# A change to a kernel

A Trainium2 kernel in Tile for eight cores. Each change is traced through the code before it is run; then its result is given, and at the end why.

## The inputs

From the reference program:

~~~python
kernel_name = 'mk_decoder_postln_d1_seqx_r8_105677'
~~~

The reference program's inputs, by name, type and shape, before any split over the cores:

~~~text
x: bfloat16 [32, 128, 128]
ctx_1024: bfloat16 [32, 128, 128]
L0_attn_wq: bfloat16 [16, 128, 8]
L0_attn_bq: bfloat16 [16, 1, 8]
L0_attn_wk: bfloat16 [16, 128, 8]
L0_attn_bk: bfloat16 [16, 1, 8]
L0_attn_wv: bfloat16 [16, 128, 8]
L0_attn_bv: bfloat16 [16, 1, 8]
L0_attn_wo: bfloat16 [128, 128]
L0_attn_bo: bfloat16 [128]
L0_xattn_Wk: bfloat16 [8, 8]
L0_xattn_Wq: bfloat16 [8, 8]
L0_xattn_Wv: bfloat16 [8, 8]
L0_xattn_Wo: bfloat16 [128, 128]
L0_ffn_W1: bfloat16 [512, 128]
L0_ffn_b1: bfloat16 [512]
L0_ffn_W2: bfloat16 [128, 512]
L0_ffn_b2: bfloat16 [128]
~~~

## The kernel

This version passes the check below.

~~~python
import numpy as np
import ml_dtypes
from concourse import mybir
import concourse.bass as bass
from concourse.libnrt import PhysicalAddress, get_dma_mask_from_physical, logical_to_physical_core_id
BF = mybir.dt.bfloat16
F32 = mybir.dt.float32
F16 = mybir.dt.float16
ACT = mybir.ActivationFunctionType
ALU = mybir.AluOpType
AX = mybir.AxisListType
SQ8 = float(1.0 / np.sqrt(8.0))
EPS = 1e-5
def input_shard_spec():
    s = ("core_a", "core_b", "hbm")
    return {"x": (s, None, None), "ctx_1024": (s, None, None)}
def _consts():
    p = np.arange(128)
    ident = np.eye(128, dtype=np.float32)
    blk = ((p[:, None] // 8) == (p[None, :] // 8)).astype(np.float32)
    mask4 = (((p[:, None] // 8) % 4) == np.arange(4)[None, :]).astype(np.float32)
    cb = np.concatenate([ident, blk], axis=1).astype(ml_dtypes.bfloat16)
    cf = np.concatenate([ident, mask4], axis=1).astype(np.float32)
    return cb, cf
def kernel(tc, ins, outs):
    nc = tc.nc
    x, ctx = ins["x"], ins["ctx_1024"]
    out = outs[0]
    cb_np, cf_np = _consts()
    cb_d = nc.inline_tensor(cb_np, name="cb_tab")
    cf_d = nc.inline_tensor(cf_np, name="cf_tab")
    from contextlib import ExitStack
    es = ExitStack()
    cst = es.enter_context(tc.sbuf_pool(name="cst", bufs=1))
    wk2 = es.enter_context(tc.sbuf_pool(name="wk2", bufs=2))
    wk4 = es.enter_context(tc.sbuf_pool(name="wk4", bufs=4))
    ps_s = es.enter_context(tc.psum_pool(name="ps_s", bufs=3))
    ps_m = es.enter_context(tc.psum_pool(name="ps_m", bufs=1))
    def T(shape, dt, name):
        return cst.tile(shape, dt, name=name)
    x_sb = T([128, 4, 128], BF, "x_sb")
    ctx_sb = T([128, 4, 128], BF, "ctx_sb")
    blk_sb = T([128, 128], BF, "blk_sb")
    idf_sb = T([128, 128], F32, "idf_sb")
    mask4 = T([128, 4], F32, "mask4")
    wq_sb = T([128, 16, 8], BF, "wq_sb")
    wk_sb = T([128, 16, 8], BF, "wk_sb")
    w16 = T([16, 2, 128, 8], BF, "w16")
    wv_sb = T([128, 16, 8], BF, "wv_sb")
    bv_sb = T([128, 128], BF, "bv_sb")
    wo_sb = T([128, 128], BF, "wo_sb")
    xwo_sb = T([128, 128], BF, "xwo_sb")
    xw8 = T([8, 3, 8], BF, "xw8")
    w1_sb = T([128, 4, 128], BF, "w1_sb")
    b1_sb = T([128, 4], BF, "b1_sb")
    w2_sb = T([128, 512], BF, "w2_sb")
    b2_sb = T([128, 128], BF, "b2_sb")
    rows = T([128, 3, 128], BF, "rows")
    E0 = T([128, 512], BF, "E0")
    idb_t = T([128, 128], BF, "idb")
    idb = idb_t[:]
    idf = idf_sb[:]
    blk = blk_sb[:]
    PE_, ACT_, DVE_, POOL_, SP_ = (mybir.EngineType.PE, mybir.EngineType.Activation, mybir.EngineType.DVE,
                                   mybir.EngineType.Pool, mybir.EngineType.SP)
    def psb(shape, dt, name):
        return ps_s.tile(shape, dt, name=name, tag="s")
    M = [ps_m.tile([128, 512], F32, name=f"M{i}") for i in range(2)]
    def bfv(i, lo, n):
        return M[i][:, lo:lo + n // 2].bitcast(BF)
    ms = tc.manual_schedule(engines={PE_, ACT_, DVE_})
    ms.__enter__()
    ms2 = tc.manual_schedule(engines={POOL_, SP_})
    ms2.__enter__()
    nc.vector.memset(rows[:], 0.0)
    xr = x[:, :, :].rearrange("b t d -> t b d")
    nc.sync.dma_start(x_sb[:, 0:1, :], xr[:, 0:1, :])
    nc.sync.dma_start(w16[:, 0], ins["L0_attn_wq"][:, :, :])
    nc.sync.dma_start(w16[:, 1], ins["L0_attn_wk"][:, :, :])
    for i, nm in enumerate(("L0_attn_bq", "L0_attn_bk")):
        nc.sync.dma_start(rows[0:1, i, :], ins[nm][:, :, :].rearrange("h o e -> o (h e)"))
    nc.sync.dma_start(x_sb[:, 1:4, :], xr[:, 1:4, :])
    nc.sync.dma_start(wv_sb[:], ins["L0_attn_wv"][:, :, :].rearrange("h d e -> d h e"))
    nc.sync.dma_start(bv_sb[:], ins["L0_attn_bv"][:, :, :].rearrange("h o e -> (h o e)").partition_broadcast(128))
    nc.sync.dma_start(wo_sb[:], ins["L0_attn_wo"][:, :])
    nc.sync.dma_start(rows[0:1, 2, :], ins["L0_attn_bo"][:].unsqueeze(0))
    nc.sync.dma_start(xw8[:, 0, :], ins["L0_xattn_Wk"][:, :])
    nc.sync.dma_start(xw8[:, 1, :], ins["L0_xattn_Wq"][:, :])
    nc.sync.dma_start(xw8[:, 2, :], ins["L0_xattn_Wv"][:, :])
    nc.sync.dma_start(ctx_sb[:], ctx[:, :, :].rearrange("b t d -> t b d"))
    nc.sync.dma_start(blk_sb[:], cb_d[:, 128:256])
    nc.sync.dma_start(xwo_sb[:], ins["L0_xattn_Wo"][:, :])
    nc.sync.dma_start(w1_sb[:], ins["L0_ffn_W1"][:, :].rearrange("(c p) d -> p c d", p=128))
    nc.sync.dma_start(w2_sb[:], ins["L0_ffn_W2"][:, :])
    nc.sync.dma_start(idf_sb[:], cf_d[:, 0:128])
    nc.sync.dma_start(b1_sb[:], ins["L0_ffn_b1"][:].rearrange("(c p) -> p c", p=128))
    nc.sync.dma_start(b2_sb[:], ins["L0_ffn_b2"][:].partition_broadcast(128))
    warm = T([128, 1], F32, "warm")
    nc.vector.memset(warm[:], 0.0)
    nc.vector.memset(E0[:], 0.0)
    nc.vector.memset(E0[0:1, 0:384], 1.0)
    wdump = T([128, 1], F32, "wdump")
    nc.scalar.activation(wdump[:], warm[:], ACT.Exp)
    nc.gpsimd.memset(idb, 0.0)
    nc.gpsimd.affine_select(out=idb, in_=idb, compare_op=ALU.not_equal, fill=1.0, base=0,
                            pattern=[[-1, 128]], channel_multiplier=1)
    nhalf = T([128, 4], F32, "nhalf")
    nc.gpsimd.memset(nhalf[:], -0.5)
    eps4 = T([128, 4], F32, "eps4")
    nc.gpsimd.memset(eps4[:], EPS)
    V9 = T([128, 4, 16, 9], BF, "V9")
    C9 = T([128, 4, 16, 9], BF, "C9")
    nc.gpsimd.memset(V9[:, :, :, 8:9], 1.0)
    nc.gpsimd.memset(C9[:, :, :, 8:9], 1.0)
    ally = [T([128, 8, 256], BF, f"ally{j}") for j in range(2)]
    r127 = T([2, 128], F32, "r127")
    nc.gpsimd.memset(r127[:], 1.0 / 127.0)
    neg = T([128, 512], F16, "neg")
    nc.gpsimd.memset(neg[:], -1536.0)
    c1536 = T([128, 1], F32, "c1536")
    nc.gpsimd.memset(c1536[:], 1536.0)
    c0255 = T([128, 2], F32, "c0255")
    nc.gpsimd.memset(c0255[:, 0:1], 0.0)
    nc.gpsimd.memset(c0255[:, 1:2], 255.0)
    wq2 = wq_sb[:].rearrange("p h e -> p (h e)")
    wk2_ = wk_sb[:].rearrange("p h e -> p (h e)")
    wv2 = wv_sb[:].rearrange("p h e -> p (h e)")
    xT = T([128, 512], BF, "xT")
    Qm = T([128, 4, 512], BF, "Qm")
    QT = T([128, 256], BF, "QT")
    KT = T([128, 512], BF, "KT")
    woT = T([128, 128], BF, "woT")
    uwq = psb([128, 8, 16], BF, "uwq")
    uwk = psb([128, 8, 16], BF, "uwk")
    uc = psb([128, 2, 512], F32, "uc")
    def filler(t, n, w=512):
        for _ in range(n):
            nc.tensor.matmul(t[:, 0:w], E0[:, 384:512], E0[:, 0:w], start=True, stop=True)
    filler(uc[:, 0, :], 2)
    b0 = slice(0, 128)
    b1 = slice(128, 256)
    b13 = slice(128, 512)
    nc.tensor.transpose(bfv(0, 0, 128), x_sb[:, 0, :], idb)
    for i, uw in enumerate((uwq, uwk)):
        for e in range(8):
            nc.tensor.transpose(uw[:, e, :], w16[:, i, :, e], idb[0:16, 0:16])
    filler(uc[:, 0, :], 1)
    ua = psb([128, 128], F32, "ua")
    ub = psb([128, 128], F32, "ub")
    nc.vector.tensor_reduce(mask4[:], idb.rearrange("p (g j e) -> p j g e", g=4, j=4), AX.XY, ALU.add)
    nc.vector.tensor_copy(xT[:, b0], bfv(0, 0, 128))
    nc.vector.tensor_copy(wq_sb[:], uwq[:].rearrange("d e h -> d h e"))
    nc.scalar.activation(wk_sb[:], uwk[:].rearrange("d e h -> d h e"), ACT.Copy)
    nc.tensor.matmul(ua[:], wq2, xT[:, b0], start=True, stop=False)
    nc.tensor.matmul(ua[:], rows[:, 0, :], E0[:, b0], start=False, stop=True)
    nc.tensor.matmul(ub[:], wk2_, xT[:, b0], start=True, stop=False)
    nc.tensor.matmul(ub[:], rows[:, 1, :], E0[:, b0], start=False, stop=True)
    def qmask(o, src):
        nc.vector.tensor_tensor(o, src.unsqueeze(1).to_broadcast([128, 4, 128]),
                                mask4[:].unsqueeze(2).to_broadcast([128, 4, 128]), ALU.mult)
    qmask(Qm[:, :, b0], ua[:])
    nc.scalar.activation(KT[:, b0], ub[:], ACT.Copy)
    for b in range(1, 4):
        nc.tensor.transpose(bfv(1, 0, 384)[:, 128 * (b - 1):128 * b], x_sb[:, b, :], idb)
    nc.vector.tensor_copy(xT[:, b13], bfv(1, 0, 384))
    KKm = T([128, 4, 512], BF, "KKm")
    x1 = T([128, 4, 128], BF, "x1")
    x1T = T([128, 4, 128], BF, "x1T")
    x2 = T([128, 4, 128], F32, "x2")
    stat = T([128, 2, 3], F32, "stat")
    wo2T = T([128, 128], BF, "wo2T")
    PT, units, On, OT, Ysb, rd, mv, rs = {}, {}, {}, {}, {}, {}, {}, {}
    def S(k):
        n, u = k // 2, k % 2
        t = units[k] = psb([128, 2, 4, 128], F32, "sc")
        bs = slice(128 * (n % 4), 128 * (n % 4) + 128)
        if n < 4:
            for g in (2 * u, 2 * u + 1):
                r = slice(32 * g, 32 * g + 32)
                nc.tensor.matmul(t[:, g % 2], KT[r, bs], Qm[r, :, bs], start=True, stop=True, tile_position=(32 * g, 0))
        else:
            for j in range(4):
                for g in (2 * u, 2 * u + 1):
                    r = slice(32 * g, 32 * g + 32)
                    nc.tensor.matmul(t[:, g % 2, j, :], KKm[r, j, bs], x1T[r, n - 4, :], start=True, stop=True,
                                     tile_position=(32 * g, 0))
    def Ex(k):
        n, u = k // 2, k % 2
        if u == 0:
            PT[n] = wk4.tile([128, 2, 8, 128], BF, name="PT", tag="PT")
        nc.scalar.activation(PT[n][:, u].rearrange("p h q -> p (h q)"),
                             units[k][:].rearrange("p a h q -> p (a h q)"), ACT.Exp, scale=SQ8)
    def AV(n, hs=range(16)):
        Vn = V9 if n < 4 else C9
        for h in hs:
            nc.tensor.matmul(M[0][:, 9 * h:9 * h + 9], PT[n][:, h // 8, h % 8, :], Vn[:, n % 4, h, :],
                             start=True, stop=True)
    O = M[0][:, 0:144].rearrange("p (h e) -> p h e", e=9)
    rdall = T([128, 8, 16], F32, "rdall")
    def recip(n):
        nc.vector.reciprocal(rdall[:, n, :], O[:, :, 8])
    def omul(n):
        On[n] = wk2.tile([128, 16, 8], BF, name="On", tag="On")
        nc.vector.tensor_tensor(On[n][:], O[:, :, 0:8], rdall[:, n, :].unsqueeze(2).to_broadcast([128, 16, 8]), ALU.mult)
    def OTt(n):
        nc.tensor.transpose(bfv(1, 320, 128), On[n][:].rearrange("p h e -> p (h e)"), idb)
    def OTc(n):
        OT[n] = wk2.tile([128, 128], BF, name="OT", tag="OT")
        nc.vector.tensor_copy(OT[n][:], bfv(1, 320, 128))
    def Yp(n):
        return M[1][:, 128 * (n % 2):128 * (n % 2) + 128]
    def WO(n):
        Y = Yp(n)
        if n < 4:
            nc.tensor.matmul(Y, E0[:, 0:128], rows[:, 2, :], start=True, stop=False)
            nc.tensor.matmul(Y, xT[:, 128 * n:128 * n + 128], idb, start=False, stop=False)
            nc.tensor.matmul(Y, OT[n][:], woT[:], start=False, stop=True)
        elif n < 7:
            nc.tensor.matmul(Y, OT[n][:], wo2T[:], start=True, stop=True)
        else:
            nc.tensor.matmul(Y, x1T[:, n - 4, :], idb, start=True, stop=False)
            nc.tensor.matmul(Y, OT[n][:], wo2T[:], start=False, stop=True)
    Yv = {}
    def yadd(n):
        if n == 7:
            Yv[n] = Yp(n)
        elif n < 4:
            Ysb[n] = wk2.tile([128, 128], F32, name="Ysb", tag="Ysb")
            nc.vector.tensor_copy(Ysb[n][:], Yp(n))
            Yv[n] = Ysb[n][:]
        else:
            Ysb[n] = wk2.tile([128, 128], F32, name="Ysb", tag="Ysb")
            nc.vector.tensor_tensor(Ysb[n][:], Yp(n), x1[:, n - 4, :], ALU.add)
            Yv[n] = Ysb[n][:]
    sts, ves, mms = {}, {}, {}
    def bns(n):
        sts[n] = wk2.tile([128, 6], F32, name="st", tag="st")
        nc.vector.bn_stats(sts[n][:], Yv[n])
    def bna(n):
        mv[n] = wk2.tile([128, 2], F32, name="mv", tag="mv")
        nc.vector.bn_aggr(mv[n][:], sts[n][:])
    def vep(n):
        rs[n] = wk2.tile([128, 1], F32, name="rs", tag="rs")
        ve = wk2.tile([128, 1], F32, name="ve", tag="ve")
        nc.vector.tensor_scalar(ve[:], mv[n][:, 1:2], EPS, None, ALU.add)
        nc.gpsimd.tensor_tensor(rs[n][:], ve[:], nhalf[:, 0:1], ALU.pow)
    def lnorm(n):
        if n < 4:
            nc.vector.tensor_scalar(x1[:, n, :], Yv[n], mv[n][:, 0:1], rs[n][:, 0:1], ALU.subtract, ALU.mult)
        else:
            eng = nc.gpsimd if n < 7 else nc.vector
            eng.tensor_scalar(x2[:, n - 4, :], Yv[n], mv[n][:, 0:1], rs[n][:, 0:1], ALU.subtract, ALU.mult)
    def mmx(n):
        mms[n] = wk2.tile([128, 2], F32, name="mm", tag="mm")
        nc.vector.tensor_reduce(mms[n][:, 0:1], Yv[n], AX.X, ALU.max)
        nc.vector.tensor_reduce(mms[n][:, 1:2], Yv[n], AX.X, ALU.min)
    def stt(n):
        nc.vector.tensor_scalar(stat[:, :, 2], mms[n][:], mv[n][:, 0:1], rs[n][:, 0:1], ALU.subtract, ALU.mult)
    def xTt(n):
        nc.tensor.transpose(bfv(1, 256, 128), x1[:, n, :], idb)
    def xTc(n):
        nc.vector.tensor_copy(x1T[:, n, :], bfv(1, 256, 128))
    def rest_qk():
        nc.tensor.matmul(M[1][:, 0:384], wk2_, xT[:, b13], start=True, stop=False)
        nc.tensor.matmul(M[1][:, 0:384], rows[:, 1, :], E0[:, 0:384], start=False, stop=True)
        nc.tensor.matmul(M[0][:, 0:384], wq2, xT[:, b13], start=True, stop=False)
        nc.tensor.matmul(M[0][:, 0:384], rows[:, 0, :], E0[:, 0:384], start=False, stop=True)
        nc.vector.tensor_copy(KT[:, b13], M[1][:, 0:384])
        qmask(Qm[:, :, b1], M[0][:, 0:128])
    def q_side():
        nc.vector.tensor_copy(QT[:], M[0][:, 128:384])
    def q_mask(b):
        for j in range(4):
            nc.gpsimd.tensor_scalar(Qm[:, j, 128 * b:128 * b + 128], QT[:, 128 * b - 256:128 * b - 128],
                                    mask4[:, j:j + 1], 0.0, ALU.mult, ALU.add)
    def v_side_pe():
        for b in range(4):
            nc.tensor.matmul(M[1][:, 128 * b:128 * b + 128], xT[:, 128 * b:128 * b + 128], wv2, start=True, stop=True)
    def v_side():
        nc.vector.tensor_tensor(V9[:, :, :, 0:8], M[1][:].rearrange("p (b h e) -> p b h e", b=4, e=8),
                                bv_sb[:].rearrange("p (h e) -> p h e", e=8).unsqueeze(1).to_broadcast([128, 4, 16, 8]),
                                ALU.add)
    def wo_side():
        nc.tensor.transpose(bfv(0, 0, 128), wo_sb[:], idb)
        nc.vector.tensor_copy(woT[:], bfv(0, 0, 128))
    cT = T([128, 512], BF, "cT")
    w8 = T([8, 3, 16, 8], BF, "w8")
    id8 = T([8, 16, 8], BF, "id8")
    BDM2 = T([128, 2, 128], BF, "BDM2")
    BDM, BDv = BDM2[:, 0, :], BDM2[:, 1, :]
    KKT = T([128, 512], BF, "KKT")
    xwoT = T([128, 128], BF, "xwoT")
    r2 = lambda ap: ap.rearrange("p h e -> p (h e)")
    bc = lambda ap, n: ap.unsqueeze(1).to_broadcast([8, n, 8])
    def c_side_pool():
        nc.gpsimd.tensor_copy(id8[:], bc(idb[0:8, 0:8], 16))
        for i in range(3):
            nc.gpsimd.tensor_copy(w8[:, i], bc(xw8[:, i, :], 16))
    def c9_pool():
        for b in range(4):
            nc.gpsimd.tensor_copy(C9[:, b, :, 0:8], ctx_sb[:, b, :].rearrange("p (h e) -> p h e", e=8))
    def c_side():
        cu = psb([128, 2, 512], F32, "cu")
        cub = cu[:, 0, 0:256].bitcast(BF)
        for b in range(4):
            nc.tensor.transpose(cub[:, 128 * b:128 * b + 128], ctx_sb[:, b, :], idb)
        nc.tensor.matmul(cu[:, 0, 256:384], r2(w8[:, 0]), r2(w8[:, 1]), start=True, stop=True)
        nc.tensor.matmul(cu[:, 0, 384:512], r2(id8[:]), r2(w8[:, 2]), start=True, stop=True)
        nc.vector.tensor_tensor(BDM2[:], cu[:, 0, 256:512].rearrange("p (i c) -> p i c", i=2),
                                blk.unsqueeze(1).to_broadcast([128, 2, 128]), ALU.mult)
        nc.vector.tensor_copy(cT[:], cub)
        return cu
    def KK(cu):
        nc.tensor.matmul(cu[:, 1, :], BDM, cT[:], start=True, stop=True)
    def KKc(cu):
        nc.vector.tensor_copy(KKT[:], cu[:, 1, :])
    def KKmask(eng, c, j):
        if eng is nc.vector:
            eng.tensor_scalar(KKm[:, j, c], KKT[:, c], mask4[:, j:j + 1], None, ALU.mult)
        else:
            eng.tensor_scalar(KKm[:, j, c], KKT[:, c], mask4[:, j:j + 1], 0.0, ALU.mult, ALU.add)
    def xwo_1():
        nc.tensor.transpose(bfv(0, 256, 128), xwo_sb[:], idb)
        nc.vector.tensor_copy(xwoT[:], bfv(0, 256, 128))
    def xwo_2():
        nc.tensor.matmul(M[0][:, 384:512], BDv, xwoT[:], start=True, stop=True)
        nc.vector.tensor_copy(wo2T[:], M[0][:, 384:512])
    wm = T([128, 2], F32, "wm")
    wmm = T([2, 1], F32, "wmm")
    wmd = T([2, 2], F32, "wmd")
    sw = T([128, 2], F32, "sw")
    isw = T([128, 2], F32, "isw")
    b1f = T([128, 4], F32, "b1f")
    wsrc = (w1_sb[:].rearrange("p c d -> p (c d)"), w2_sb[:])
    wqa = [T([128, 512], F16, f"wqa{i}") for i in range(2)]
    wqT = [T([128, 4, 128], BF, f"wqT{i}") for i in range(2)]
    def wq_max(i):
        nc.vector.tensor_reduce(wm[:, i:i + 1], wsrc[i], AX.X, ALU.max, apply_absolute_value=True)
    idf2 = T([128, 2, 128], F32, "idf2")
    def idf2_pool():
        for i in range(2):
            nc.gpsimd.tensor_scalar(idf2[:, i, :], idf, (1.0 - 2.0 * i) / 255.0, 0.0, ALU.mult, ALU.add)
    def wq_s1():
        nc.tensor.transpose(M[0][0:2, 384:512], wm[:], idf)
        nc.vector.tensor_reduce(wmm[:], M[0][0:2, 384:512], AX.X, ALU.max)
        nc.vector.tensor_scalar(wmd[:], idf[0:2, 0:2], wmm[:, 0:1], None, ALU.mult)
    def wq_s2():
        nc.tensor.matmul(M[0][:, 256:258], r127[:], wmd[:], start=True, stop=True)
        nc.vector.tensor_scalar(sw[:], M[0][:, 256:258], 1e-8, None, ALU.max)
        nc.vector.reciprocal(isw[:], sw[:])
    def b1cast():
        nc.vector.tensor_copy(b1f[:], b1_sb[:])
    V_, P_ = nc.vector, nc.gpsimd
    lo_h, hi_h, all_h = slice(0, 256), slice(256, 512), slice(0, 512)
    S(0)
    S(1)
    rest_qk()
    c_side_pool()
    for n in range(0, 8):
        Ex(2 * n)
        Ex(2 * n + 1)
        pa, pb, pc = n - 1, n - 2, n - 3
        A, B, C = pa >= 0, pb >= 0, 0 <= pc < 4
        if C:
            xTt(pc)
            xTc(pc)
        if n == 0:
            v_side_pe()
            q_side()
            q_mask(2)
            q_mask(3)
        if n == 1:
            cu = c_side()
        if n < 3:
            S(2 * n + 2)
        if A:
            AV(pa)
        if 3 <= n < 7:
            S(2 * n + 2)
        if n == 0:
            v_side()
            wo_side()
        if n == 1:
            KK(cu)
        if B:
            yadd(pb)
            bns(pb)
        if A:
            recip(pa)
        if B:
            bna(pb)
        if A:
            omul(pa)
        if B:
            vep(pb)
        if n == 1:
            KKc(cu)
            c9_pool()
            KKmask(P_, lo_h, 0)
            KKmask(P_, lo_h, 1)
        if n == 2:
            KKmask(V_, all_h, 2)
            KKmask(P_, hi_h, 0)
            KKmask(P_, hi_h, 1)
        if n < 7:
            S(2 * n + 3)
        if n == 7:
            wq_s2()
            x2T_ps = psb([128, 2, 512], F32, "x2T_ps")
            def mmr(i, lo, hi):
                nc.vector.tensor_reduce(stat[:, 0, i:i + 1], x2T_ps[:, 0, lo:hi], AX.X, ALU.max)
                nc.vector.tensor_reduce(stat[:, 1, i:i + 1], x2T_ps[:, 0, lo:hi], AX.X, ALU.min)
            wT_ps = x2T_ps[:, 1, :].bitcast(BF).rearrange("p (i c d) -> p i c d", i=2, c=4)
            def x2t(b):
                nc.tensor.transpose(x2T_ps[:, 0, 128 * b:128 * b + 128], x2[:, b, :], idf)
            for i, src in ((0, w1_sb[:].rearrange("p c d -> p (c d)")), (1, w2_sb[:])):
                for c in range(4):
                    nc.tensor.transpose(wT_ps[:, i, c, :], src[:, 128 * c:128 * c + 128], idb)
        if A:
            OTt(pa)
            OTc(pa)
        if A:
            WO(pa)
        if n == 2:
            KKmask(V_, all_h, 3)
        if B:
            lnorm(pb)
        if n == 3:
            idf2_pool()
            xwo_1()
            xwo_2()
        if n == 4:
            wq_max(0)
            b1cast()
            nc.gpsimd.memset(ally[0][:].bitcast(F32), 0.0)
        if n == 5:
            wq_max(1)
            nc.gpsimd.memset(ally[1][:].bitcast(F32), 0.0)
        if n == 6:
            wq_s1()
        if n == 7:
            AV(7, range(8))
            x2t(0)
            mmr(0, 0, 128)
    def wq_a(i):
        nc.scalar.activation(wqa[i][:], wT_ps[:, i].rearrange("p c d -> p (c d)"), ACT.Identity, bias=c1536[:, 0:1],
                             scale=isw[:, i:i + 1])
    def wq_b(i):
        nc.vector.tensor_scalar(wqa[i][:], wqa[i][:], 1536.0 + 127.0, 1536.0 - 127.0, ALU.min, ALU.max)
    def wq_c(i):
        nc.vector.tensor_scalar(wqT[i][:].rearrange("p c d -> p (c d)"), wqa[i][:], -1536.0, None, ALU.add)
    wq_a(0)
    wq_a(1)
    gd = T([128, 1], F32, "gd")
    nc.scalar.activation(gd[:], warm[:], ACT.Gelu)
    AV(7, range(8, 16))
    yadd(6)
    bns(6)
    recip(7)
    bna(6)
    omul(7)
    vep(6)
    OTt(7)
    x2t(1)
    lnorm(6)
    OTc(7)
    WO(7)
    wq_b(0)
    wq_c(0)
    yadd(7)
    bns(7)
    bna(7)
    vep(7)
    mmx(7)
    w1T, w2T = wqT
    hps = [None] * 4
    hus = [psb([128, 2, 512], F32, "h_ps") for _ in range(2)]
    def hneg(c):
        hps[c] = hus[c // 2][:, c % 2, :]
        nc.tensor.matmul(hps[c], w1T[:, c, :], neg[:], start=True, stop=False)
    filler(hus[0][:, 0, :], 2)
    x2t(2)
    mmr(1, 128, 384)
    stt(7)
    hneg(0)
    hneg(1)
    ms2.__exit__(None, None, None)
    def xsend(mine, k):
        n = mine.shape[2]
        every = T([128, 8, 2 * n], F32, f"gevery{k}")
        with tc.collective(replica_groups=[list(range(8))], shared_outs=[every[:]], sems=1) as cc:
            inc = cc.remote_dma_broadcast_einops(every[:], mine.rearrange("p i j -> p (i j)"), remote_sem=cc.sems[0],
                                                 repeat="R p f -> S p R f")
            cc.wait_inc(cc.sems[0], inc, acquire=[every[:]])
        return every
    def scal1(every, k):
        er = T([128, 2], F32, f"er{k}")
        ev = every[:].rearrange("p r (i j) -> p i r j", i=2)
        nc.vector.tensor_reduce(er[:, 0:1], ev[:, 0], AX.XY, ALU.max)
        nc.vector.tensor_reduce(er[:, 1:2], ev[:, 1], AX.XY, ALU.min)
        g_ps = M[0][:, 0:256].rearrange("p (i q) -> p i q", i=2)
        for i in range(2):
            nc.tensor.matmul(g_ps[:, i, :], er[:, i:i + 1].to_broadcast([128, 128]), idf2[:, i, :], start=True, stop=True)
        g = T([128, 2], F32, f"g{k}")
        nc.vector.tensor_reduce(g[:], g_ps, AX.X, ALU.max)
        s = T([128, 1], F32, f"s{k}")
        nc.vector.tensor_scalar(s[:], g[:, 0:1], g[:, 1:2], 1e-8, ALU.add, ALU.max)
        inv = T([128, 1], F32, f"inv{k}")
        nc.vector.reciprocal(inv[:], s[:])
        return g, s, inv
    def scal_z(g, inv, k):
        z = T([128, 1], F32, f"z{k}")
        nc.vector.tensor_scalar(z[:], g[:, 1:2], inv[:, 0:1], -255.0, ALU.mult, ALU.mult)
        return z
    def scal_l(z, k):
        l16 = T([128, 1], F16, f"l16{k}")
        nc.vector.tensor_scalar(l16[:], z[:], -255.0, 1536.0, ALU.max, ALU.add)
        return l16
    def scal_lo(l16, k):
        lo = T([128, 2], F32, f"lo{k}")
        nc.vector.scalar_tensor_tensor(lo[:], l16[:].to_broadcast([128, 2]), 1536.0, c0255[:], ALU.min, ALU.add)
        return lo
    def scal3(s, k):
        sx = T([128, 1], F32, f"sx{k}")
        nc.vector.tensor_scalar(sx[:], s[:], sw[:, k:k + 1], None, ALU.mult)
        return sx
    every1 = xsend(stat[:], 0)
    lnorm(7)
    x2t(3)
    xs = T([128, 4, 4, 32], F32, "xs")
    xsf = xs[:].rearrange("p t b q -> p (t b q)")
    nc.scalar.activation(xs[:].rearrange("p t b q -> p b q t"),
                         x2T_ps[:, 0, :].rearrange("p (b q t) -> p b q t", b=4, t=4), ACT.Copy)
    wq_b(1)
    wq_c(1)
    hneg(2)
    hneg(3)
    g, s_, inv = scal1(every1, 0)
    xa = T([128, 512], F16, "xa")
    xq = T([128, 512], F16, "xq")
    nc.scalar.activation(xa[:, 256:512], xsf[:, 256:512], ACT.Identity, bias=c1536[:, 0:1], scale=inv[:, 0:1])
    z = scal_z(g, inv, 0)
    nc.vector.tensor_scalar(xa[:, 0:256], xsf[:, 0:256], inv[:, 0:1], 1536.0, ALU.mult, ALU.add)
    l16 = scal_l(z, 0)
    sx = scal3(s_, 0)
    lo = scal_lo(l16, 0)
    for i in range(2):
        nc.vector.tensor_scalar(xq[:, 256 * i:256 * i + 256], xa[:, 256 * i:256 * i + 256], lo[:, 0:1], lo[:, 1:2], ALU.max, ALU.min)
    h = T([128, 4, 512], BF, "h")
    junk = T([128, 8, 512], BF, "junk")
    hm = T([128, 2, 4], F32, "hm")
    for c in range(4):
        nc.tensor.matmul(hps[c], w1T[:, c, :], xq[:], start=False, stop=True)
    for c in range(4):
        nc.scalar.activation(h[:, c, :], hps[c], ACT.Gelu, bias=b1f[:, c:c + 1], scale=sx[:, 0:1])
        nc.vector.tensor_scalar(junk[:, 2 * c, :], h[:, c, :], 1.0, -3e38, ALU.mult, ALU.max, accum_out=hm[:, 0, c:c + 1])
        nc.vector.tensor_scalar(junk[:, 2 * c + 1, :], h[:, c, :], 1.0, 3e38, ALU.mult, ALU.min, accum_out=hm[:, 1, c:c + 1])
    gs = T([128, 1], F32, "gs")
    nc.scalar.activation(gs[:], c1536[:], ACT.Sqrt)
    xp_ps = psb([128, 4, 128], F32, "xp_ps")
    for t in range(4):
        nc.tensor.transpose(xp_ps[:, t, :], xsf[:, 128 * t:128 * t + 128], idf)
    ops = [psb([128, 2, 128], F32, "o_ps") for _ in range(2)]
    def o_neg(j):
        for c in range(4):
            nc.tensor.matmul(ops[j][:], neg[:, 0:128], w2T[:, c, :].unsqueeze(1).to_broadcast([128, 2, 128]),
                             start=(c == 0), stop=False)
    o_neg(0)
    filler(M[1], 2)
    every2 = xsend(hm[:], 1)
    x2b = T([128, 4, 128], F32, "x2b")
    nc.vector.tensor_tensor(x2b[:], xp_ps[:], b2_sb[:].unsqueeze(1).to_broadcast([128, 4, 128]), ALU.add)
    o_neg(1)
    filler(M[1], 1)
    g, s_, inv = scal1(every2, 1)
    ha = T([128, 4, 512], F16, "ha")
    hq = T([128, 4, 512], F16, "hq")
    for p_ in range(2):
        nc.scalar.activation(ha[:, 2 * p_:2 * p_ + 2, 256:512], h[:, 2 * p_:2 * p_ + 2, 256:512], ACT.Identity,
                             bias=c1536[:, 0:1], scale=inv[:, 0:1])
    z = scal_z(g, inv, 1)
    nc.vector.tensor_scalar(ha[:, 0:2, 0:256], h[:, 0:2, 0:256], inv[:, 0:1], 1536.0, ALU.mult, ALU.add)
    l16 = scal_l(z, 1)
    nc.vector.tensor_scalar(ha[:, 2:4, 0:256], h[:, 2:4, 0:256], inv[:, 0:1], 1536.0, ALU.mult, ALU.add)
    lo = scal_lo(l16, 1)
    sx = scal3(s_, 1)
    y = [T([128, 2, 128], BF, f"y{j}") for j in range(2)]
    for j in range(2):
        cs = slice(256 * j, 256 * j + 256)
        if j == 0:
            nc.vector.tensor_scalar(hq[:, :, cs], ha[:, :, cs], lo[:, 0:1], lo[:, 1:2], ALU.max, ALU.min)
        else:
            for p_ in range(2):
                nc.vector.tensor_scalar(hq[:, 2 * p_:2 * p_ + 2, cs], ha[:, 2 * p_:2 * p_ + 2, cs], lo[:, 0:1], lo[:, 1:2],
                                        ALU.max, ALU.min)
        for i in range(2):
            t = 2 * j + i
            for c in range(4):
                nc.tensor.matmul(ops[j][:, i, :], hq[:, c, 128 * t:128 * t + 128], w2T[:, c, :], start=False, stop=(c == 3 and i == 1))
    eps1 = eps4[:, 0:1]
    pre = T([128, 4, 128], F32, "pre")
    mv3 = T([128, 4, 2], F32, "mv3")
    sd3 = T([128, 4], F32, "sd3")
    rs3 = T([128, 4], F32, "rs3")
    nb3 = T([128, 4], F32, "nb3")
    st3 = [wk4.tile([128, 6], F32, name="st3", tag="st3") for _ in range(4)]
    def ln3_pre(j):
        for t in (2 * j, 2 * j + 1):
            nc.vector.scalar_tensor_tensor(pre[:, t, :], ops[j][:, t % 2, :], sx[:, 0:1], x2b[:, t, :], ALU.mult, ALU.add)
    def ln3_st(j):
        for t in (2 * j, 2 * j + 1):
            nc.vector.bn_stats(st3[t][:], pre[:, t, :])
        for t in (2 * j, 2 * j + 1):
            nc.vector.bn_aggr(mv3[:, t, :], st3[t][:])
        nc.scalar.activation(sd3[:, 2 * j:2 * j + 2], mv3[:, 2 * j:2 * j + 2, 1], ACT.Sqrt, bias=eps1)
    def ln3_y(j):
        p = slice(2 * j, 2 * j + 2)
        nc.vector.reciprocal(rs3[:, p], sd3[:, p])
        nc.vector.scalar_tensor_tensor(nb3[:, p], mv3[:, p, 0], -1.0, rs3[:, p], ALU.mult, ALU.mult)
        t = 2 * j
        nc.vector.tensor_scalar(y[j][:, 0, :], pre[:, t, :], mv3[:, t, 0:1], rs3[:, t:t + 1], ALU.subtract, ALU.mult)
        t += 1
        nc.scalar.activation(y[j][:, 1, :], pre[:, t, :], ACT.Identity, bias=nb3[:, t:t + 1], scale=rs3[:, t:t + 1])
    ln3_pre(0)
    ln3_st(0)
    ln3_pre(1)
    ln3_y(0)
    ln3_st(1)
    ln3_y(1)
    orr = out[:, :, :].rearrange("(r b) q d -> r (b q d)", r=8).rearrange("r (p t d) -> p r (t d)", p=128, t=4)
    with tc.collective(replica_groups=[list(range(8))], shared_outs=[a[:] for a in ally], sems=2) as cc:
        for j in range(2):
            for arm in tc.SwitchCoreId([POOL_], n=128):
                r = arm.logical % 8
                phys = [logical_to_physical_core_id(arm.logical - r + i, 0) for i in range(8)]
                root = PhysicalAddress.from_phys(phys[0])
                masks = [get_dma_mask_from_physical(p, phys[0]) for p in phys]
                if r == 0:
                    if j == 0:
                        cc.wait_entry_barrier(synchronizes=[a[:] for a in ally])
                    cc.wait_inc(cc.sems[j], sum(m.bit_count() for m in masks[1:]), acquire=[ally[j][:]])
                else:
                    cc.remote_dma(ally[j][:, r, :], y[j][:].rearrange("p i d -> p (i d)"), remote_sem=cc.sems[j],
                                  pid=root.pnc, routing_id=root.rid, dma_engine_mask=masks[r])
    with tc.manual_schedule(engines={SP_}):
        for j in range(2):
            nc.sync.dma_start(orr[:, 0, 256 * j:256 * j + 256], y[j][:].rearrange("p i d -> p (i d)"))
            nc.sync.dma_start(orr[:, 1:8, 256 * j:256 * j + 256], ally[j][:, 1:8, :])
    ms.__exit__(None, None, None)
    es.close()
~~~

## The check

Each version is built for the chip and then run in the instruction-level simulator with its race detector on. The run must end, and the outputs must be finite and agree with the reference within bounds. A version can fail by a data race, a semaphore race, a deadlock, NaN or inf, wrong values, a read of memory that it has not written, or a refusal by the build. The simulator fills memory that was never written with NaN and refuses most reads of bytes that still belong to an earlier tile. Tile gives a tile its slot at its first write; tiles of one tag take their slots in the order in which the code first writes them, while other ready work may be reordered; a deadlock over slots is found when the kernel is built. The race detector takes semaphore waits and drains, with what follows from them, as order. Queue order serves between TensorE's matmuls and transposes, except in the row-tile case below; on another engine it does not order a compute instruction's write after an earlier compute instruction's read, whatever the distance. It also counts as data races, when nothing orders them, two engines on one PSUM bank and 32-partition quadrant, reads included; two matmuls from different row tiles of one tiling mode into one bank and quadrant; and two Pool instructions in which different Q7 cores both read or both write the same 16 partitions, the cores being counted from each operand's start partition. A wait on an engine's compute instruction covers its earlier compute instructions. Most reads of SBUF or PSUM bytes last written under another tensor's name are refused, padding included.

## Change 1, to the kernel above

~~~diff
--- before.py
+++ after.py
@@ -144,7 +144,6 @@
     for i, uw in enumerate((uwq, uwk)):
         for e in range(8):
             nc.tensor.transpose(uw[:, e, :], w16[:, i, :, e], idb[0:16, 0:16])
-    filler(uc[:, 0, :], 1)
     ua = psb([128, 128], F32, "ua")
     ub = psb([128, 128], F32, "ub")
     nc.vector.tensor_reduce(mask4[:], idb.rearrange("p (g j e) -> p j g e", g=4, j=4), AX.XY, ALU.add)
@@ -162,7 +161,7 @@
     nc.scalar.activation(KT[:, b0], ub[:], ACT.Copy)
     for b in range(1, 4):
         nc.tensor.transpose(bfv(1, 0, 384)[:, 128 * (b - 1):128 * b], x_sb[:, b, :], idb)
-    nc.vector.tensor_copy(xT[:, b13], bfv(1, 0, 384))
+    nc.scalar.activation(xT[:, b13], bfv(1, 0, 384), ACT.Copy)
     KKm = T([128, 4, 512], BF, "KKm")
     x1 = T([128, 4, 128], BF, "x1")
     x1T = T([128, 4, 128], BF, "x1T")
@@ -260,19 +259,19 @@
         nc.tensor.transpose(bfv(1, 256, 128), x1[:, n, :], idb)
     def xTc(n):
         nc.vector.tensor_copy(x1T[:, n, :], bfv(1, 256, 128))
-    def rest_qk():
-        nc.tensor.matmul(M[1][:, 0:384], wk2_, xT[:, b13], start=True, stop=False)
-        nc.tensor.matmul(M[1][:, 0:384], rows[:, 1, :], E0[:, 0:384], start=False, stop=True)
-        nc.tensor.matmul(M[0][:, 0:384], wq2, xT[:, b13], start=True, stop=False)
-        nc.tensor.matmul(M[0][:, 0:384], rows[:, 0, :], E0[:, 0:384], start=False, stop=True)
-        nc.vector.tensor_copy(KT[:, b13], M[1][:, 0:384])
-        qmask(Qm[:, :, b1], M[0][:, 0:128])
+    def qk(w, bank, i, lo, hi):
+        xs_ = xT[:, 128 + lo:128 + hi]
+        nc.tensor.matmul(bank[:, lo:hi], w, xs_, start=True, stop=False)
+        nc.tensor.matmul(bank[:, lo:hi], rows[:, i, :], E0[:, lo:hi], start=False, stop=True)
     def q_side():
         nc.vector.tensor_copy(QT[:], M[0][:, 128:384])
     def q_mask(b):
         for j in range(4):
-            nc.gpsimd.tensor_scalar(Qm[:, j, 128 * b:128 * b + 128], QT[:, 128 * b - 256:128 * b - 128],
-                                    mask4[:, j:j + 1], 0.0, ALU.mult, ALU.add)
+            o, i_ = Qm[:, j, 128 * b:128 * b + 128], QT[:, 128 * b - 256:128 * b - 128]
+            if b == 2 and j >= 2:
+                nc.vector.tensor_scalar(o, i_, mask4[:, j:j + 1], None, ALU.mult)
+            else:
+                nc.gpsimd.tensor_scalar(o, i_, mask4[:, j:j + 1], 0.0, ALU.mult, ALU.add)
     def v_side_pe():
         for b in range(4):
             nc.tensor.matmul(M[1][:, 128 * b:128 * b + 128], xT[:, 128 * b:128 * b + 128], wv2, start=True, stop=True)
@@ -319,12 +318,13 @@
             eng.tensor_scalar(KKm[:, j, c], KKT[:, c], mask4[:, j:j + 1], None, ALU.mult)
         else:
             eng.tensor_scalar(KKm[:, j, c], KKT[:, c], mask4[:, j:j + 1], 0.0, ALU.mult, ALU.add)
-    def xwo_1():
-        nc.tensor.transpose(bfv(0, 256, 128), xwo_sb[:], idb)
-        nc.vector.tensor_copy(xwoT[:], bfv(0, 256, 128))
-    def xwo_2():
-        nc.tensor.matmul(M[0][:, 384:512], BDv, xwoT[:], start=True, stop=True)
-        nc.vector.tensor_copy(wo2T[:], M[0][:, 384:512])
+    def xwo_1(cu):
+        o = cu[:, 0, 256:320].bitcast(BF)
+        nc.tensor.transpose(o, xwo_sb[:], idb)
+        nc.vector.tensor_copy(xwoT[:], o)
+    def xwo_2(cu):
+        nc.tensor.matmul(cu[:, 0, 384:512], BDv, xwoT[:], start=True, stop=True)
+        nc.vector.tensor_copy(wo2T[:], cu[:, 0, 384:512])
     wm = T([128, 2], F32, "wm")
     wmm = T([2, 1], F32, "wmm")
     wmd = T([2, 2], F32, "wmd")
@@ -334,27 +334,35 @@
     wsrc = (w1_sb[:].rearrange("p c d -> p (c d)"), w2_sb[:])
     wqa = [T([128, 512], F16, f"wqa{i}") for i in range(2)]
     wqT = [T([128, 4, 128], BF, f"wqT{i}") for i in range(2)]
-    def wq_max(i):
-        nc.vector.tensor_reduce(wm[:, i:i + 1], wsrc[i], AX.X, ALU.max, apply_absolute_value=True)
+    wm4 = T([128, 2, 2], F32, "wm4")
+    def wq_max(i, k):
+        nc.vector.tensor_reduce(wm4[:, i, k:k + 1], wsrc[i][:, 256 * k:256 * k + 256], AX.X, ALU.max,
+                                apply_absolute_value=True)
     idf2 = T([128, 2, 128], F32, "idf2")
     def idf2_pool():
         for i in range(2):
             nc.gpsimd.tensor_scalar(idf2[:, i, :], idf, (1.0 - 2.0 * i) / 255.0, 0.0, ALU.mult, ALU.add)
-    def wq_s1():
-        nc.tensor.transpose(M[0][0:2, 384:512], wm[:], idf)
-        nc.vector.tensor_reduce(wmm[:], M[0][0:2, 384:512], AX.X, ALU.max)
+    def wq_s1(bank):
+        nc.vector.tensor_reduce(wm[:], wm4[:], AX.X, ALU.max)
+        nc.tensor.transpose(bank[0:2, 0:128], wm[:], idf)
+        nc.vector.tensor_reduce(wmm[:], bank[0:2, 0:128], AX.X, ALU.max)
         nc.vector.tensor_scalar(wmd[:], idf[0:2, 0:2], wmm[:, 0:1], None, ALU.mult)
-    def wq_s2():
-        nc.tensor.matmul(M[0][:, 256:258], r127[:], wmd[:], start=True, stop=True)
-        nc.vector.tensor_scalar(sw[:], M[0][:, 256:258], 1e-8, None, ALU.max)
+    def wq_s2(bank):
+        nc.tensor.matmul(bank[:, 128:130], r127[:], wmd[:], start=True, stop=True)
+        nc.vector.tensor_scalar(sw[:], bank[:, 128:130], 1e-8, None, ALU.max)
         nc.vector.reciprocal(isw[:], sw[:])
     def b1cast():
         nc.vector.tensor_copy(b1f[:], b1_sb[:])
     V_, P_ = nc.vector, nc.gpsimd
     lo_h, hi_h, all_h = slice(0, 256), slice(256, 512), slice(0, 512)
     S(0)
+    qk(wk2_, M[1], 1, 0, 128)
+    qk(wq2, M[0], 0, 0, 128)
     S(1)
-    rest_qk()
+    qk(wk2_, M[1], 1, 128, 384)
+    nc.vector.tensor_copy(KT[:, b1], M[1][:, 0:128])
+    qmask(Qm[:, :, b1], M[0][:, 0:128])
+    nc.vector.tensor_copy(KT[:, 256:512], M[1][:, 128:384])
     c_side_pool()
     for n in range(0, 8):
         Ex(2 * n)
@@ -364,37 +372,45 @@
         if C:
             xTt(pc)
             xTc(pc)
+        if n < 2:
+            S(2 * n + 2)
         if n == 0:
-            v_side_pe()
+            qk(wq2, M[0], 0, 128, 384)
             q_side()
             q_mask(2)
             q_mask(3)
+            v_side_pe()
+            v_side()
+            wo_side()
+        if A:
+            AV(pa)
         if n == 1:
             cu = c_side()
-        if n < 3:
+        if 2 <= n < 7:
             S(2 * n + 2)
-        if A:
-            AV(pa)
-        if 3 <= n < 7:
-            S(2 * n + 2)
-        if n == 0:
-            v_side()
-            wo_side()
-        if n == 1:
-            KK(cu)
         if B:
             yadd(pb)
             bns(pb)
-        if A:
+        if A and n != 2:
             recip(pa)
         if B:
             bna(pb)
-        if A:
+        if A and n != 2:
             omul(pa)
         if B:
             vep(pb)
+        if n == 2:
+            recip(pa)
+            omul(pa)
+        if 3 <= n < 7:
+            wq_max((n - 3) // 2, (n - 3) % 2)
+        if n < 7:
+            S(2 * n + 3)
         if n == 1:
+            KK(cu)
             KKc(cu)
+            xwo_1(cu)
+            xwo_2(cu)
             c9_pool()
             KKmask(P_, lo_h, 0)
             KKmask(P_, lo_h, 1)
@@ -402,10 +418,7 @@
             KKmask(V_, all_h, 2)
             KKmask(P_, hi_h, 0)
             KKmask(P_, hi_h, 1)
-        if n < 7:
-            S(2 * n + 3)
         if n == 7:
-            wq_s2()
             x2T_ps = psb([128, 2, 512], F32, "x2T_ps")
             def mmr(i, lo, hi):
                 nc.vector.tensor_reduce(stat[:, 0, i:i + 1], x2T_ps[:, 0, lo:hi], AX.X, ALU.max)
@@ -413,13 +426,13 @@
             wT_ps = x2T_ps[:, 1, :].bitcast(BF).rearrange("p (i c d) -> p i c d", i=2, c=4)
             def x2t(b):
                 nc.tensor.transpose(x2T_ps[:, 0, 128 * b:128 * b + 128], x2[:, b, :], idf)
+            wq_s1(x2T_ps[:, 0])
             for i, src in ((0, w1_sb[:].rearrange("p c d -> p (c d)")), (1, w2_sb[:])):
                 for c in range(4):
                     nc.tensor.transpose(wT_ps[:, i, c, :], src[:, 128 * c:128 * c + 128], idb)
         if A:
             OTt(pa)
             OTc(pa)
-        if A:
             WO(pa)
         if n == 2:
             KKmask(V_, all_h, 3)
@@ -427,21 +440,13 @@
             lnorm(pb)
         if n == 3:
             idf2_pool()
-            xwo_1()
-            xwo_2()
         if n == 4:
-            wq_max(0)
             b1cast()
             nc.gpsimd.memset(ally[0][:].bitcast(F32), 0.0)
         if n == 5:
-            wq_max(1)
             nc.gpsimd.memset(ally[1][:].bitcast(F32), 0.0)
-        if n == 6:
-            wq_s1()
         if n == 7:
             AV(7, range(8))
-            x2t(0)
-            mmr(0, 0, 128)
     def wq_a(i):
         nc.scalar.activation(wqa[i][:], wT_ps[:, i].rearrange("p c d -> p (c d)"), ACT.Identity, bias=c1536[:, 0:1],
                              scale=isw[:, i:i + 1])
@@ -454,19 +459,20 @@
     gd = T([128, 1], F32, "gd")
     nc.scalar.activation(gd[:], warm[:], ACT.Gelu)
     AV(7, range(8, 16))
+    wq_s2(x2T_ps[:, 0])
     yadd(6)
     bns(6)
     recip(7)
     bna(6)
     omul(7)
     vep(6)
+    x2t(0)
     OTt(7)
     x2t(1)
     lnorm(6)
     OTc(7)
     WO(7)
-    wq_b(0)
-    wq_c(0)
+    mmr(0, 0, 256)
     yadd(7)
     bns(7)
     bna(7)
@@ -478,12 +484,11 @@
     def hneg(c):
         hps[c] = hus[c // 2][:, c % 2, :]
         nc.tensor.matmul(hps[c], w1T[:, c, :], neg[:], start=True, stop=False)
+    filler(hus[0][:, 0, :], 3)
+    x2t(2)
+    mmr(1, 256, 384)
+    stt(7)
     filler(hus[0][:, 0, :], 2)
-    x2t(2)
-    mmr(1, 128, 384)
-    stt(7)
-    hneg(0)
-    hneg(1)
     ms2.__exit__(None, None, None)
     def xsend(mine, k):
         n = mine.shape[2]
@@ -531,11 +536,16 @@
     xsf = xs[:].rearrange("p t b q -> p (t b q)")
     nc.scalar.activation(xs[:].rearrange("p t b q -> p b q t"),
                          x2T_ps[:, 0, :].rearrange("p (b q t) -> p b q t", b=4, t=4), ACT.Copy)
+    wq_b(0)
+    wq_c(0)
+    hneg(0)
+    hneg(1)
     wq_b(1)
     wq_c(1)
+    g, s_, inv = scal1(every1, 0)
     hneg(2)
     hneg(3)
-    g, s_, inv = scal1(every1, 0)
+    filler(M[1], 1)
     xa = T([128, 512], F16, "xa")
     xq = T([128, 512], F16, "xq")
     nc.scalar.activation(xa[:, 256:512], xsf[:, 256:512], ACT.Identity, bias=c1536[:, 0:1], scale=inv[:, 0:1])
~~~

### Trace

1. Hunks, in order.
 - One `filler(uc...)` is removed. The `xT[:, b13]` copy moves from VectorE to ScalarE.
 - `rest_qk` becomes `qk(w, bank, i, lo, hi)` over column pieces of M[0] and M[1]. Two of the `q_mask(2)` writes move to VectorE.
 - `xwo_1` and `xwo_2` move from M[0] into `cu` (tag "s").
 - `wq_max` is halved through a new `wm4`. `wq_s1` and `wq_s2` take a `bank` argument.
 - The main loop is reordered: S(2n+2) earlier for n<2, `v_side_pe`/`v_side`/`wo_side` together, `cu` after AV(0), and recip/omul later at n=2.
 - `wq_s1` moves to n=7 in `x2T_ps[:, 0]`. `wq_s2` leaves n=7 and goes after `AV(7, range(8, 16))`. `x2t(0)` and `mmr` shift.
 - `wq_b(0)`, `wq_c(0)` and `hneg(0..1)` go after the `xs` copy, and fillers change.

2. Tag "s" slots. First writes run uc, uwq, uwk, ua, ub, S(0), S(1), S(2). Three slots of two banks plus two M banks make eight. ua takes uc's slot, released after two fillers. ub likely takes uwq's slot once `wq_sb` is copied and S(0) uwk's; S(1) and S(2) take those of ua and ub. Does S(2) at n=0 stall for ever? It needs only the reads of `ua` and `ub`, which were issued earlier. S(3) follows Ex(0), S(4) follows Ex(1), cu follows Ex(2), S(5) follows Ex(3). The last reader of `cu` is the `wo2T` copy at n=1, ahead of S(7) at n=2. Every releaser precedes its taker on each queue, so no cycle forms.

3. The `qk` pieces. `qk(wk2_, M[1], 1, 0, 128)` closes its group before `qk(wk2_, M[1], 1, 128, 384)` starts. The second `start=True` clears bits over the bank, and by the Trainium skill's PSUM page it clears bits and not data. M[1][:, 0:128] therefore still holds its sum when `nc.vector.tensor_copy(KT[:, b1], M[1][:, 0:128])` reads it. `E0[:, lo:hi]` reaches at most column 384, inside the ones. M[0] is filled the same way: 0:128, read by `qmask`, then 128:384 at n=0, read by `q_side`. S(2) reads KT and Qm in b1, both written before the loop. S(4) reads Qm 256:384 at n=1, after `q_mask(2)`; its four j planes are written by Pool (0,1) and VectorE (2,3), at separate bytes.

4. The ScalarE copy of `bfv(1, 0, 384)` reads bf16 from PSUM and writes SBUF, which is legal. `qk` reads its result from `xT`, so the matmuls into M[1] come after it through a data dependency.

5. `xwo_1(cu)`: `cu[:, 0, 256:320]` as BF holds 128 elements. It overwrites the region that `BDM2` was built from, but that VectorE read is earlier in the code, so it carries a dependency. `cu[:, 0, 384:512]` was read by the same instruction. BDv is ready, and `xwo_sb` and `idb` are loaded. `wo2T` is first read by WO(4) at n=5, so the move is in order.

6. `wm4`: trips n=3,4,5,6 give (i,k) = (0,0),(0,1),(1,0),(1,1), all four columns. At n=7 `tensor_reduce(wm[:], wm4[:], AX.X, ALU.max)` takes [128,2,2] to [128,2]. Everything read there has been written. The transpose puts [2,128] in `x2T_ps[0:2, 0, 0:128]`, `wmm` reads exactly that, and `wmd` follows.

7. `wq_s2` is the only writer of `sw` and `isw`: `nc.vector.reciprocal(isw[:], sw[:])`. Who reads `isw`, and when? `wq_a(i)` does, with `scale=isw[:, i:i + 1]`. The calls `wq_a(0)` and `wq_a(1)` stand straight after the definitions of `wq_b` and `wq_c`, before `gd`. Did the diff move them? One hunk ends at the body of `wq_a` (old line 447), and the next begins at old line 454 with `gd = T(...)`. The six lines between are the two definitions of two lines each and the two calls, so the calls are untouched.

8. Code order after the change is therefore:
 - n=7: `wq_s1(x2T_ps[:, 0])`, the `wT_ps` transposes, `AV(7, range(8))`;
 - `wq_a(0)`, `wq_a(1)`, gd;
 - `AV(7, range(8, 16))`, `wq_s2(x2T_ps[:, 0])`.

 Before, `wq_s2()` ran at the top of the n=7 block, ahead of both calls. Now both reads of `isw` are traced with no earlier write. Dependencies follow traced order, so the later reciprocal becomes a write after a read: it must wait for `wq_a`, rather than the reverse. Manual scheduling keeps ScalarE in code order, and no other line writes `isw`.

9. Could the read find usable bytes? `isw` is its own tile in the bufs=1 pool `cst`, with no memset. Its bytes are never written under that name before the ScalarE scale operand reads them, so the memory is NaN-filled. If the read were let through, `wqa` would be NaN. The refusal at the read comes first.

10. Remaining places. `x2t(0)` overwrites columns 0:128 of `x2T_ps` after `wmm` was read, and `x2t(1)` overwrites 128:130 after `sw` was read. `mmr(0, 0, 256)` follows both. `filler(M[1], 1)` follows `lnorm(7)`, the last reader of Yp(7). hus[0] is first written by a filler and hus[1] by `hneg(2)`, and each `hneg` restarts its bank. `sw` in `scal3` comes much later, written. Nothing else stands out.

11. Weighing: slots, banks and accumulation groups close. The fault is `wq_a` reading `isw` before `wq_s2` writes it, and it is certain on every schedule since the traced order itself is inverted. The forecast is a read of never-written memory; a NaN result or a builder refusal at the same read is the less likely label.

Verdict before the run: it reads memory that it has not written, or goes out of bounds (chance of passing: 3 in 100).

### Result

The version read memory that it had not written, or went out of bounds.

~~~text
concourse.bass_interp.WorkerFailure: Worker process crashed during simulation: 1 (exit code 1), 2 (exit code 1), 3 (exit code 1), 4 (exit code 1), 5 (exit code 1), 6 (exit code 1), 7 (exit code 1), 8 (exit code 1)
Worker 1 raised RuntimeError: Attempt to read data for sbuf tensor isw_246 (id: 60) accessed memory that's uninitialized
(The other workers' errors are in this exception's `raised`, and on stderr.)
~~~

## Trying a fix

Steps 7 to 9 found it: `isw_246` in worker 1's message is the `isw` tile that `wq_a(0)` reads as scale. A repair must trace `wq_s2` before `wq_a(0)`; moving that one call there also keeps ScalarE's order with the Gelu.

~~~diff
--- before.py
+++ after.py
@@ -455,4 +455,5 @@
     def wq_c(i):
         nc.vector.tensor_scalar(wqT[i][:].rearrange("p c d -> p (c d)"), wqa[i][:], -1536.0, None, ALU.add)
+    wq_s2(x2T_ps[:, 0])
     wq_a(0)
     wq_a(1)
@@ -460,5 +461,4 @@
     nc.scalar.activation(gd[:], warm[:], ACT.Gelu)
     AV(7, range(8, 16))
-    wq_s2(x2T_ps[:, 0])
     yadd(6)
     bns(6)
~~~

The reciprocal now writes `isw` before both scale reads, and `wmd` and `x2T_ps` are already written in the n=7 trip. The matmul at columns 128:130 still precedes `x2t(0)` and `x2t(1)`, so nothing overwrites it before `sw` is read. No slot is added and no wait turns back on itself. The first run stopped at this read, so a fault in the later reordering of `hneg`, fillers and `mmr` could have stayed hidden; the code shows none. Chance of passing: 88 in 100.

The patched version passed the check.

The pass confirms that `isw` is written before both scale reads and the check found no later fault; the patched version was not run on a chip. The patch cures the fault. It gives up the place the change chose for `wq_s2`: its matmul now stands ahead of the eight matmuls of `AV(7, range(8, 16))`. Moving both `wq_a` calls below `wq_s2` would also put the write first.

## Why change 1 failed

The rule is the check's own: most reads of memory never written are refused, this scale read among them. Tile orders accesses as the code makes them, so a read with no earlier write has nothing to wait for. Before the change only the place of `wq_s2()` in the `if n == 7:` block protected the two calls.

A chip would be harmed too (not run): `wq_a` would scale the FFN weights by whatever bytes lay in `isw`.

The trace in hindsight. Steps 7 and 8 decided it, and they hold: the `wq_a` calls were untouched, and `wq_s2`, the only writer of `isw`, now followed them.

Step 2's "Every releaser precedes its taker on each queue" went further than its own list, which stops at S(7) and omits later takers such as `x2T_ps`, `hus`, `xp_ps` and `ops`. The patched version keeps the same tag order and was built and ran, which settles that doubt.

The first run also settles which of step 11's labels applies: the read was refused, rather than NaN being reported.

To carry over. When a change moves a helper that writes a tile later in a Tile kernel, find every reader of the bytes it writes in code order, including calls outside the diff, and check that the first write still precedes them.
